# A change to a kernel

A Trainium2 kernel in raw Bass. Each change is traced through the code before it is run; then its result is given, and at the end why.

## The inputs

From the reference program:

~~~python
kernel_name = 'mk_conv_preact_d1_conv_nhwc384_839e98'
_drawn_inputs = setup_inputs
def setup_inputs(seed: int = 0):
    np.random.seed(seed)
    _w = jnp.asarray
    def _rec_inputs():
        import jax
        import jax.numpy as jnp
        _gk = jax.random.key(seed)
        x = -0.000357 + 1 * jax.random.normal(jax.random.fold_in(_gk, 1), (16, 56, 56, 384), jnp.float32)
        return x
    x = _rec_inputs()
    def _L0_conv_setup():
        import jax, jax.numpy as jnp
        import numpy as np
        WS = 7
        HEADS = 12
        HEAD_DIM = 32
        EMBED = 384
        SHIFTED = True
        DISP = WS // 2
        N = WS * WS
        NEG = float('-inf')
        def _shift_masks():
            ul = np.zeros((N, N), np.float32)
            ul[-DISP * WS:, :-DISP * WS] = NEG
            ul[:-DISP * WS, -DISP * WS:] = NEG
            lr = np.zeros((WS, WS, WS, WS), np.float32)
            lr[:, -DISP:, :, :-DISP] = NEG
            lr[:, :-DISP, :, -DISP:] = NEG
            lr = lr.reshape(N, N)
            return (ul, lr)
        def _rel_indices():
            idx = np.array([[x, y] for x in range(WS) for y in range(WS)])
            rel = idx[None, :, :] - idx[:, None, :] + WS - 1
            return rel
        key = jax.random.key(seed)
        k1, k2, k3, k4, k5 = jax.random.split(key, 5)
        B, H, W = (16, 56, 56)
        x = jax.random.normal(k1, (B, H, W, EMBED), jnp.float32)
        w_qkv = jax.random.normal(k2, (3 * HEADS * HEAD_DIM, EMBED), jnp.float32) * 0.02
        pos_emb = jax.random.normal(k3, (2 * WS - 1, 2 * WS - 1), jnp.float32)
        w_out = jax.random.normal(k4, (EMBED, HEADS * HEAD_DIM), jnp.float32) * 0.02
        b_out = jax.random.normal(k5, (EMBED,), jnp.float32) * 0.02
        return {'x': x, 'w_qkv': w_qkv, 'pos_emb': pos_emb, 'w_out': w_out, 'b_out': b_out}
    _L0_conv_all = _L0_conv_setup()
    _L0_conv_in = {k: v for k, v in _L0_conv_all.items() if k in ('w_qkv', 'pos_emb', 'w_out', 'b_out', )}
    del _L0_conv_all
    return {
        "x": x,
        "L0_conv_w_qkv": _L0_conv_in["w_qkv"],
        "L0_conv_pos_emb": _L0_conv_in["pos_emb"],
        "L0_conv_w_out": _L0_conv_in["w_out"],
        "L0_conv_b_out": _L0_conv_in["b_out"],
    }
def setup_inputs(seed=0):
    import zlib
    import numpy as np
    out = dict(_drawn_inputs(seed))
    spreads = {}
    factors = {'L0_conv_b_out': 2.851}
    for name, (base, spread) in spreads.items():
        noise = np.random.default_rng([zlib.crc32(name.encode()), seed]).standard_normal(out[name].shape)
        drawn = base * np.exp(spread * noise) if base else spread * noise
        out[name] = jnp.asarray(drawn.astype(out[name].dtype))
    for name, factor in factors.items():
        out[name] = (out[name] * factor).astype(out[name].dtype)
    return out
~~~

## The kernel

This version passes the check below. Parts that the changes do not touch are left out, as marked.

~~~python
from contextlib import ExitStack
from dataclasses import dataclass
import numpy as np
import concourse.bass as bass
from concourse import mybir
B, H, W, C = 16, 56, 56, 384
WS, HEADS, HD = 7, 12, 32
DISP = WS // 2
N = WS * WS
NW = W // WS
ROWS = B * (H // WS)
PAIRS = NW // 2
PT = 2 * N
RT = NW * N
HH = HEADS // 2
PAD = 64
KC = C // 128
GROUPS = 32
GC = C // GROUPS
EPS = 1e-5
TALL = WS - DISP
BIG = 1e30
SP_, SLABS, ST = 112, 4, 7
HALVES = 2 * SLABS
IMG_ROWS = H // WS
LAST = ROWS // 2 - 1
CONSTS = [("ident", 128), ("perm_in", 2 * PT), ("perm_out", 128), ("flip", 128), ("mask_rows", 512),
# ... lines 28 to 33 left out
CONST_COLS = _at
BIAS_ROWS, MASK_ROWS, MAX_ROWS = (0, 64), (49, 50, 51, 125, 126), (52, 113)
def place(kind, r, wc):
    if kind == 0:
        return r * 2 * WS + wc
    return wc * TALL + r if r < TALL else 2 * WS * TALL + wc * DISP + (r - TALL)
# ... lines 40 to 59 left out
    for at in BIAS_ROWS:
# ... lines 61 to 64 left out
    for at in MAX_ROWS:
# ... lines 66 to 90 left out
def need(eng, sem, value):
    if isinstance(value, int) and value <= 0:
        return
    eng.wait_ge(sem, value)
FILL = [([("q", 0)], [("k", 0)], [("q", 1)]),
# ... lines 96 to 98 left out
ROW_UNITS = [("q", 0), ("k", 0), ("q", 1), ("k", 1), ("q", 2), ("k", 2), ("x", 0), ("v", 0), ("x", 1), ("v", 1), ("x", 2),
             ("v", 2), ("v", 3)]
STAT_KINDS = ("mean", "var")
FZ_MEAN, FZ_SPREAD, FZ = 6, 8, 21
MEAN_STEPS, ROOT_STEPS = FZ_SPREAD - 2, FZ - FZ_SPREAD - 1
SCALES_MADE, BS_MADE, SC_MADE = 6, 13, 17
LEAD = 4
BN_SPREAD, BN_EARLY = [5, 0, 0, 3, 5, 0, 0, 3], [6, 6, 5, 7, 0, 0, 0, 0]
BN_WAITING = [8, 0, 0, 0, 8, 0, 0, 0], [8, 0, 0, 0, 0, 0, 0, 0]
PARTS = IMG_ROWS // 2
STAT_PART = PARTS - 2
@dataclass(frozen=True)
class Tick:
# ... lines 112 to 114 left out
    def n(self):
        return self.image * PARTS + self.part
    @property
    def known(self):
        return isinstance(self.image, int)
    @property
    def first(self):
        return self.known and self.n == 0
    @property
    def last(self):
        return self.known and self.n == LAST
    @property
    def measures(self):
        return not (self.known and self.image == B - 1)
    @property
    def finishes(self):
        return self.part == STAT_PART and self.measures
    @property
    def back(self):
        return Tick(self.image, self.part - 1) if self.part else Tick(self.image - 1, PARTS - 1)
    @property
    def ahead_image(self):
        return self.image + (self.part + 1) // PARTS
CHUNKS, OVER, SHARE = RT // 128, RT % 128, 128 // (RT % 128)
IN_IMAGE = H // WS
XB, XB_AHEAD, BIAS_AHEAD = 8, 6, 2
STEPS = PAIRS * ROWS + 6
def chunk_at(t):
    row, p = divmod(t, PAIRS)
    row, part = {2: (row - 1, 0), 3: (row - 1, 1), 0: (row - 2, 2), 1: (row - 2, CHUNKS)}[p]
    if not 0 <= row < ROWS or part == CHUNKS and row % SHARE != SHARE - 1:
        return None
    return row, part
CHUNK_STEPS = [t for t in range(STEPS) if chunk_at(t)]
CHUNK_INDEX = {chunk_at(t): o for o, t in enumerate(CHUNK_STEPS)}
def chunks_before(t):
    return sum(u < t for u in CHUNK_STEPS)
def pieces(row, part):
    if part == CHUNKS:
        half = OVER * IN_IMAGE
        return [(half * i, half * i + half, row // IN_IMAGE + i + 1 - SHARE // IN_IMAGE, None) for i in range(SHARE // IN_IMAGE)]
    image, r = divmod(row, IN_IMAGE)
    out, top, a, b = [], (WS * r + DISP) * W, part * 128, part * 128 + 128
    cut = H * W - top
    if a < cut:
        out.append((0, min(b, cut) - a, image, top + a))
    if b > cut:
        out.append((max(a, cut) - a, 128, image, max(a, cut) - cut))
    return out
def moved(o):
    return 16 * sum(len(pieces(*chunk_at(CHUNK_STEPS[i]))) for i in range(o % XB, o + 1, XB))
def step_units(tk, k):
    first, second, third = ([u for u in part if u[0] != "x" or not tk.last] for part in FILL[k % 4])
    return first, second, [("mean", 0)] * (k == 4 and tk.finishes) + [("var", 0)] * (k == 5 and tk.finishes) + third
def units_in(tk, ks=range(8)):
    return [u for k in ks for part in step_units(tk, k) for u in part]
PRO_UNITS = 12 + 2 + 2 + 3 + 13
IMAGE_UNITS = sum(len(units_in(Tick(0, part))) for part in range(PARTS))
def units_before(tk):
    return PRO_UNITS + tk.image * IMAGE_UNITS + sum(len(units_in(Tick(tk.image, part))) for part in range(tk.part))
def unit_at(tk, k, kind, i):
    return len(units_in(tk, range(k))) + units_in(tk, [k]).index((kind, i))
def x_before(tk, k):
    return [(k - 1, u, c) for u, c in units_in(tk, [k - 1]) if u == "x"] if k else []
assert not any(u == "x" for u, _ in units_in(Tick(0, 0), [7]))
X_TICK = [next(k for k in range(4) if ("x", c) in units_in(Tick(0, 0), [k])) for c in range(KC)]
ROW_FIRST = PRO_UNITS - 13
def v_unit(tk, odd, p):
    if tk.first and odd == 0:
        return ROW_FIRST + ROW_UNITS.index(("v", p))
    k, by = (0 if odd else 4) + (2 if p < 2 else 3), tk if odd else tk.back
    return units_before(by) + unit_at(by, k, "v", p)
def build(nc, x, w_qkv, pos, w_out, b_out, const, y):
    fp32, f16, bf16, i32 = mybir.dt.float32, mybir.dt.float16, mybir.dt.bfloat16, mybir.dt.int32
    ALU, ACT, AX = mybir.AluOpType, mybir.ActivationFunctionType, mybir.AxisListType
    RMAX = bass.bass_isa.ReduceOp.max
    xt = x.rearrange("b h (e s) c -> b (h e) s c", s=SLABS * ST)
    ctx = ExitStack()
    with ctx:
        def sb(name, shape, dt):
            return ctx.enter_context(nc.sbuf_tensor(name, shape, dt))
        def sem(name):
            return ctx.enter_context(nc.semaphore(name))
        cst = sb("cst", [128, CONST_COLS], fp32)
        def const_of(name, rows=128):
            a, b = CONST_AT[name]
            return cst[0:rows, a:b]
# ... lines 202 to 206 left out
        with nc.sbuf_tensor("wnat", [128, 9, C], fp32) as wnat:
# ... lines 208 to 269 left out
        ps_sa = ctx.enter_context(nc.psum_tensor("ps_sa", [128, 2, 512], fp32))
        ps_st = ctx.enter_context(nc.psum_tensor("ps_st", [128, 2, 512], fp32))
        ps_pv = ctx.enter_context(nc.psum_tensor("ps_pv", [128, 512], fp32))
        ps_post = ctx.enter_context(nc.psum_tensor("ps_post", [128, 512], fp32))
        ps_pj = [ctx.enter_context(nc.psum_tensor(f"ps_pj{i}", [128, 512], fp32)) for i in range(2)]
# ... lines 275 to 292 left out
        s_pj = sem("unit_in_psum")
        s_pjr = sem("unit_taken")
        s_hi = sem("high_part_written")
        s_xh = sem("x_high_written")
        s_xl = sem("x_low_written")
        s_xb = sem("residual_made")
        s_sa = sem("scores_in_psum")
# ... lines 300 to 305 left out
        s_tc = sem("shift_rows_taken")
        s_rb = sem("shift_rows_spread")
        s_st = sem("transposed_scores_in_psum")
        s_ph = sem("probabilities_high")
        s_pl = [sem("probabilities_low_first"), sem("probabilities_low_second")]
        s_pv = sem("attended_in_psum")
# ... lines 312 to 319 left out
        K_LOW, K_HIGH, Q_HIGH, Q_LOW = range(4)
        STACK = 12 * 16
        LOADS = (2 * 3 + 4) * 16
        def weight_bank(u):
            return (ps_pj[0], ps_pj[1], ps_post, ps_pv, ps_st[:, 0, :], ps_st[:, 1, :])[u % 6]
        def unit_count(tk, k, kind, i):
            return units_before(tk) + unit_at(tk, k, kind, i) + 1
        def hi_index(tk, k, kind, i):
            before = 10 + 20 * tk.n + 10 * (k // 4)
            return before + [u for u in ROW_UNITS if u[0] != "x"].index((kind, i))
        def x_units(tk, k, c):
            return 6 + 6 * tk.n + 3 * (k // 4) + c
        def x_free(tk, odd):
            if tk.first and not odd:
                return ROW_FIRST + ROW_UNITS.index(("v", PAIRS - 1)) + 1
            return unit_count(tk if odd else tk.back, 3 if odd else 7, "v", PAIRS - 1)
# ... lines 336 to 348 left out
                pieces.append((k * na, split, dram[bass.ds(row_a, na), 0:DISP, :].rearrange("r c f -> c r f")))
                pieces.append((split, split + k * nb, dram[bass.ds(row_b, nb), c0:W, :].rearrange("r c f -> c r f")))
                pieces.append((split + k * nb, PT, dram[bass.ds(row_b, nb), 0:DISP, :].rearrange("r c f -> c r f")))
            for a, b, d in pieces:
                eng.dma_start(tile_of[a:b], d).then_inc(sems, 16)
        x_flat, y_flat = (a.rearrange("b h w c -> b (h w) c") for a in (x, y))
        def chunk_of(dram, image, token, n):
            if token is None:
                top = (WS * IN_IMAGE + DISP - 1) % H
                return dram[image, top:H:WS, W - OVER:W, :]
            return (x_flat if dram is x else y_flat)[image, token:token + n, :]
        def attended_parts(at, row, p):
            to = at[:, row % 2, :, :].rearrange("p c (r w) -> p c r w", w=W)
            from_ = at_out[:, :, 0:PT].rearrange("p c (r w) -> p c r w", w=2 * WS)
            first = 2 * WS * p + DISP
            n = min(2 * WS, W - first)
            parts = [(to[:, :, :, first:first + n], from_[:, :, :, 0:n])]
            if n < 2 * WS:
                parts.append((to[:, :, :, 0:2 * WS - n], from_[:, :, :, n:2 * WS]))
            return parts
        def over_columns(row):
            image, r = divmod(row, IN_IMAGE)
            at = OVER * (IN_IMAGE * (image % (SHARE // IN_IMAGE)) + (r + 1) % IN_IMAGE)
            return slice(at, at + OVER)
        def rows_of(tk, odd):
            first = 2 * WS * tk.part + WS * odd
            after = 2 * WS * ((tk.part + 1) % PARTS) if odd else first + WS
            return tk.image, first + DISP, after
        def ahead(tk):
            return Tick(tk.ahead_image, (tk.part + 1) % PARTS)
        def bias_kind(tk, odd, pair):
            edge = 1 if pair == PAIRS - 1 else 0
            return (2 if odd and tk.part == PARTS - 1 else 0) + edge
        block = ctx.enter_context(nc.Block())
        @block.sync
        def _(sp):
            def slab(img, s, b):
                sp.dma_start(sx[:, b, :, :], xt[img, :, s * ST:(s + 1) * ST, :]).then_inc(s_slab[b], 16)
            slab(0, 0, 0)
            sp.dma_start(wnat[:, :, :], w_qkv.rearrange("(a p) c -> p a c", p=128)).then_inc(s_const, 16)
            slab(0, 1, 1)
            sp.dma_start(wonat[:, :, :], w_out.rearrange("(a p) c -> p a c", p=128)).then_inc(s_const, 16)
            sp.dma_start(cst[:, :], const[:, :]).then_inc(s_const, 16)
            sp.dma_start(brow[:, :], b_out.rearrange("(a c) -> a c", a=1)).then_inc(s_const, 16)
            def load_row(tk, odd):
                at = rows_of(tk, odd)
                for p in range(PAIRS):
                    load_pair(sp, xs[:, odd, p, :], s_load[odd], p, at)
            load_row(Tick(0, 0), 0)
            load_row(Tick(0, 0), 1)
            for s in range(2, SLABS):
                sp.wait_ge(s_bn, s - 1)
                slab(0, s, s % 2)
            sp.wait_ge(s_bn, SLABS - 1)
            slab(1, 0, 0)
            sp.wait_ge(s_bn, SLABS)
            slab(1, 1, 1)
            def reach(sem, value):
                if not (isinstance(value, int) and value <= 0):
                    sp.wait_ge(sem, value)
                    sp.sem_inc(s_reached, 1)
            def stack_row(b, done_units, free):
                reach(s_pjr, done_units)
                reach(s_st, free)
                for part, (kp, qp) in enumerate(((K_HIGH, Q_HIGH), (K_HIGH, Q_LOW), (K_LOW, Q_HIGH))):
                    to = slice(32 * part, 32 * part + 32)
                    for g in range(4):
                        sp.dma_start(stack[to, b, g, :, :, :],
                                     qk[32 * g:32 * g + 32, kp:qp + 1:qp - kp, :, :]).then_inc(s_stack[b], 16)
            stack_row(0, ROW_FIRST + ROW_UNITS.index(("k", KC - 1)) + 1, 0)
            def reload(tk, j):
                odd, p = j // 4, j % 4
                if tk.last:
                    return
                if p == 0:
                    reach(s_pj, ROW_FIRST + 13 if tk.first and odd else
                          (ROW_FIRST if tk.first else unit_count(tk.back, 4 * odd + X_TICK[2], "x", 2)))
                load_pair(sp, xs[:, odd, p, :], s_load[odd], p, rows_of(ahead(tk), odd))
            for j in range(LEAD):
                reload(Tick(0, 0), j)
            def step(tk):
                n = tk.n
                for k in range(8):
                    odd, p, t = k // 4, k % 4, 8 * n + k
                    if k == 5 and tk.measures:
                        reach(s_bn, SLABS + 1 + n)
                        slab_at = ((tk.part + 2) % PARTS) * ST
                        img = (tk.image + (tk.part + 2) // PARTS + 1) & (B - 1)
                        sp.dma_start(sx[:, n % 2, :, :], xt[img, :, slab_at:slab_at + ST, :]).then_inc(s_slab[n % 2], 16)
                    store(t)
                    load_chunk(t + XB_AHEAD)
                    if p == 1 and not (tk.last and odd):
                        stack_row(1 - odd, unit_count(tk, 4 * odd + 1, "k", 2), 8 * n + 4 * odd)
                    if not (tk.last and k + LEAD >= 8):
                        reload(tk if k + LEAD < 8 else ahead(tk), (k + LEAD) % 8)
            def load_chunk(t):
                if not chunk_at(t):
                    return
                o = chunks_before(t)
                if o >= XB:
                    reach(s_store[o % XB], moved(o - XB))
                for a, b, image, token in pieces(*chunk_at(t)):
                    sp.dma_start(xb[a:b, o % XB, :], chunk_of(x, image, token, b - a)).then_inc(s_dense[o % XB], 16)
            def store(t):
                if not chunk_at(t):
                    return
                o = chunks_before(t)
                reach(s_fin, o + 1)
                for a, b, image, token in pieces(*chunk_at(t)):
                    sp.dma_start(chunk_of(y, image, token, b - a), xb[a:b, o % XB, :]).then_inc(s_store[o % XB], 16)
            def image(m):
                for part in range(PARTS):
                    step(Tick(m, part))
            for m in range(B):
                image(m)
            for t in range(8 * (LAST + 1), STEPS):
                store(t)
                load_chunk(t + XB_AHEAD)
            for o in range(len(CHUNK_STEPS) - XB, len(CHUNK_STEPS)):
                sp.wait_ge(s_store[o % XB], moved(o))
        @block.gpsimd
        def _(pool):
            nc.gpsimd.memset(bn[:, :], 0.0).then_inc(s_init, 1)
            nc.gpsimd.memset(xh[:, :, :, :, :], 0.0).then_inc(s_init, 1)
            nc.gpsimd.memset(xl[:, :, :, :, :], 0.0).then_inc(s_init, 1)
            nc.gpsimd.memset(vh[:, :, :, :, :], 1.0).then_inc(s_init, 1)
            nc.gpsimd.memset(ph[:, :, :], 0.0).then_inc(s_init, 1)
            nc.gpsimd.memset(pl[:, :, :], 0.0).then_inc(s_init, 1)
            pool.wait_ge(s_init, 5)
            for w in range(2):
                nc.gpsimd.memset(ph[:, :, w * PAD + N:(w + 1) * PAD], 1.0).then_inc(s_init, 1)
            pool.wait_ge(s_pre, 3)
            nc.gpsimd.partition_all_reduce(gmax[:, :], amax[:, :], 128, RMAX).then_inc(s_gmax, 1)
            def x_low(unit, index, slot, b, c, used):
                pool.wait_ge(s_pjr, unit)
                pool.wait_ge(s_xh, index + 1)
                need(pool, s_pj, used)
                nc.gpsimd.tensor_tensor(xl[:, b, c, :, 0:N], xn[:, slot, :, :], xh[:, b, c, :, 0:N],
                                        ALU.subtract).then_inc(s_xl, 1)
            def residual(t):
                if not chunk_at(t):
                    return
                o = chunks_before(t)
                pool.wait_ge(s_dense[o % XB], moved(o))
                nc.gpsimd.tensor_tensor(xb[:, o % XB, :], xb[:, o % XB, :], bout[:, :], ALU.add).then_inc(s_xb, 1)
            for c in range(KC):
                x_low(ROW_FIRST - KC + c + 1, c, c, 0, c, 0)
            for c in range(KC):
                x_low(ROW_FIRST + ROW_UNITS.index(("x", c)) + 1, KC + c, c, 1, c, 0)
            pool.wait_ge(s_pjr, 14)
            def split_probabilities(t, spread):
                pool.wait_ge(s_rb, spread)
                pool.wait_ge(s_ph, t + 1)
                need(pool, s_pv, t)
                nc.gpsimd.tensor_tensor(pl[PAD:, :, PAD:PAD + N], pf[PAD:, :, :], ph[PAD:, :, PAD:PAD + N],
                                        ALU.subtract).then_inc(s_pl[1], 1)
            def x_lows(tk, k):
                for at, kind, c in x_before(tk, k):
                    odd = at // 4
                    x_low(unit_count(tk, at, kind, c), x_units(tk, at, c), c, odd, c, x_free(tk, odd))
            def step(tk):
                n = tk.n
                for k in range(8):
                    t = 8 * n + k
                    pool.wait_ge(s_tc, t + 1)
                    need(pool, s_st, t)
                    nc.gpsimd.tensor_tensor(
                        rb[:, :, :, :], tq[:, :, :].unsqueeze(2).broadcast_to([128, 2, HH, N]),
                        const_of("own_head").unsqueeze(1).unsqueeze(3).broadcast_to([128, 2, HH, N]),
                        ALU.mult).then_inc(s_rb, 1)
                    if not (tk.first and k < 1):
                        split_probabilities(t - 1, t + 1)
                        pool.wait_ge(s_pl[1], t)
                    if not (tk.last and k >= 4):
                        x_lows(tk, k)
                    residual(t + BIAS_AHEAD)
            def image(m):
                for part in range(PARTS):
                    step(Tick(m, part))
            for m in range(B):
                image(m)
            split_probabilities(8 * (LAST + 1) - 1, 8 * (LAST + 1))
            pool.wait_ge(s_pl[1], 8 * (LAST + 1))
            for t in range(8 * (LAST + 1), STEPS):
                residual(t + BIAS_AHEAD)
        @block.scalar
        def _(act):
            act.wait_ge(s_init, 1)
            row = 2 * WS - 1
            for r in range(WS):
                windows = bass.AP(pos.tensor, r * row, [[1, WS], [row, WS], [1, WS]])
                for at in (0, 64):
                    q = at + r * WS
                    act.dma_start(bn[q:q + WS, :].rearrange("p (r c) -> p r c", r=WS), windows).then_inc(s_const, 16)
            act.wait_ge(s_pre, SCALES_MADE)
            u = 0
            for kind in ("w", "o"):
                for c in range(KC):
                    for a in range(3 if kind == "w" else 1):
                        hi_ = wh if kind == "w" else woh
                        s = sg[:, 0:1] if kind == "w" else sg[:, 1:2]
                        act.wait_ge(s_pj, u + 1)
                        nc.scalar.activation(hi_[:, c, a * C:(a + 1) * C], weight_bank(u)[:, 0:C], ACT.Copy,
                                             scale=s).then_inc(s_cast, 1)
                        u += 1
            def high(unit, kind, i, b, p_free, stack_sem, stack_need, bank):
                act.wait_ge(s_pj, unit)
                if kind == "v":
                    need(act, s_pv, p_free)
                    nc.scalar.activation(vh[:, b, i, :, 0:HD], ps_pj[bank][:, 0:C].rearrange("p (h d) -> p h d", h=HEADS),
                                         ACT.Copy).then_inc(s_hi, 1)
                else:
                    need(act, stack_sem, stack_need)
                    nc.scalar.activation(qk[:, K_HIGH if kind == "k" else Q_HIGH, i, :], ps_pj[bank][:, 0:RT],
                                         ACT.Copy).then_inc(s_hi, 1)
            def x_high(unit, slot, b, c, used):
                act.wait_ge(s_pjr, unit)
                need(act, s_pj, used)
                nc.scalar.activation(xh[:, b, c, :, 0:N], xn[:, slot, :, :], ACT.Copy).then_inc(s_xh, 1)
            act.wait_ge(s_init, 8)
            for c in range(KC):
                x_high(ROW_FIRST - KC + c + 1, c, 0, c, 0)
            u = ROW_FIRST
            for kind, i in ROW_UNITS:
                if kind == "x":
                    x_high(u + 1, i, 1, i, 0)
                else:
                    high(u + 1, kind, i, 0, 0, None, 0, u % 2)
                u += 1
            def units(tk, k, part):
                base, n = units_before(tk), tk.n
                odd = k // 4
                for kind, i in step_units(tk, k)[part]:
                    j = unit_at(tk, k, kind, i)
                    if kind not in STAT_KINDS and kind != "x":
                        high(base + j + 1, kind, i, 1 - odd, 8 * n + 4 * odd - 4 + i + 1,
                             s_stack[odd], STACK * (n + 1), j % 2)
            def x_highs(tk, k):
                for at, kind, c in x_before(tk, k):
                    odd = at // 4
                    x_high(unit_count(tk, at, kind, c), c, odd, c, x_free(tk, odd))
            def step(tk):
                for k in range(8):
                    t = 8 * tk.n + k
                    if not (tk.first and k < 1):
                        probabilities(t - 1)
                    if k % 4 == 3 and t > 3:
                        keep_over(t - 4)
                    if not (tk.first and k < 3):
                        attended_high(t - 3)
                    if not (tk.last and k >= 4):
                        units(tk, k, 0)
                    shift_rows(t)
                    if not (tk.first and k < 1):
                        probabilities_high(t - 1)
                    if not (tk.last and k >= 4):
                        x_highs(tk, k)
                        units(tk, k, 1)
                        units(tk, k, 2)
            def attended_high(t):
                row, p = divmod(t, PAIRS)
                act.wait_ge(s_at, t + 1)
                if row >= 2:
                    act.wait_ge(s_out, CHUNK_INDEX[row - 2, CHUNKS - 1] + 1)
                for to, from_ in attended_parts(ath, row, p):
                    ins = nc.scalar.activation(to, from_, ACT.Copy)
                ins.then_inc(s_ah, 1)
            def keep_over(t):
                row = t // PAIRS
                act.wait_ge(s_al, t + 1)
                if row >= SHARE:
                    act.wait_ge(s_out, CHUNK_INDEX[row // SHARE * SHARE - 1, CHUNKS] + 1)
                for over, of in ((overh, ath), (overl, atl)):
                    ins = nc.scalar.activation(over[:, :, over_columns(row)], of[:, row % 2, :, RT - OVER:RT], ACT.Copy)
                ins.then_inc(s_over, 1)
            def shift_rows(t):
                act.wait_ge(s_tp, t + 1)
                need(act, s_rb, t)
                nc.scalar.activation(tq[:, :, :], rows_out, ACT.Copy).then_inc(s_tc, 1)
            def probabilities(t):
                act.wait_ge(s_st, t + 1)
                for w in range(2):
                    need(act, s_pl[w], t)
                nc.scalar.activation(pf[:, :, :].rearrange("p (a h) n -> p a (h n)", a=2), ps_st[:, :, 0:HH * N], ACT.Exp,
                                     scale=sc[:, 0:1])
            def probabilities_high(t):
                need(act, s_pv, t)
                for w in range(2):
                    rows = slice(w * PAD, (w + 1) * PAD)
                    e = nc.scalar.activation(
                        ph[rows, :, w * PAD:w * PAD + N].rearrange("p (a h) n -> p a h n", a=2),
                        ps_st[rows, :, 0:HH * N].rearrange("p a (h n) -> p a h n", h=HH), ACT.Exp, scale=sc[rows, 0:1])
                e.then_inc(s_ph, 1)
            act.wait_ge(s_pre, SC_MADE)
            def image(m):
                for part in range(PARTS):
                    step(Tick(m, part))
            for m in range(B):
                image(m)
            end = 8 * (LAST + 1)
            probabilities(end - 1)
            attended_high(end - 3)
            probabilities_high(end - 1)
            attended_high(end - 2)
            attended_high(end - 1)
            keep_over(end - 1)
        @block.vector
        def _(dve):
            made = [0]
            def pre(ins):
                made[0] += 1
                ins.then_inc(s_pre, 1)
                dve.wait_ge(s_pre, made[0])
            def measure(slab_slot, groups, done, b=0):
                for g in groups:
                    last = nc.vector.bn_stats(st6[:, slab_slot, g, :], sx[:, b, :, g * GC:(g + 1) * GC])
                if done:
                    last.then_inc(s_bn, 1)
            nc.vector.memset(ps_sa[:, :, :], 0.0).then_inc(s_zero, 1)
            for s in range(2):
                dve.wait_ge(s_slab[s], 16)
                measure(s, range(GROUPS), True, s)
            dve.wait_ge(s_const, 16 * (4 + 2 * WS))
            nc.vector.tensor_reduce(amax[:, 0:1], wnat[:, :, :], AX.XY, ALU.max, apply_absolute_value=True).then_inc(s_pre, 1)
            nc.vector.tensor_reduce(amax[:, 1:2], wonat[:, :, :], AX.XY, ALU.max, apply_absolute_value=True).then_inc(s_pre, 1)
            nc.vector.tensor_reduce(amax[:, 2:3], bn[:, :], AX.X, ALU.max, apply_absolute_value=True).then_inc(s_pre, 1)
            made[0] = 3
            dve.wait_ge(s_gmax, 1)
            pre(nc.vector.tensor_scalar(gmax[:, 0:2], gmax[:, 0:2], 2.0 ** -20, None, ALU.max))
            pre(nc.vector.tensor_scalar(p2[:, 0:2].bitcast(i32), gmax[:, 0:2].bitcast(i32), 0x7F800000, None, ALU.bitwise_and))
            pre(nc.vector.reciprocal(sg[:, 0:2], p2[:, 0:2]))
            pre(nc.vector.scalar_tensor_tensor(sc[:, 0:1], p2[:, 0:1], HD ** -0.5, p2[:, 0:1], ALU.mult, ALU.mult))
            pre(nc.vector.scalar_tensor_tensor(sc[:, 1:2], sg[:, 0:1], HD ** 0.5, sg[:, 0:1], ALU.mult, ALU.mult))
            pre(nc.vector.tensor_tensor(sc[:, 2:3], p2[:, 0:1], p2[:, 1:2], ALU.mult))
            pre(nc.vector.tensor_scalar(gmax[:, 2:3], gmax[:, 2:3], sc[:, 1:2], 2.0 ** -60, ALU.mult, ALU.max))
            pre(nc.vector.tensor_scalar(p2[:, 2:3].bitcast(i32), gmax[:, 2:3].bitcast(i32), 0x7F800000, None, ALU.bitwise_and))
            pre(nc.vector.reciprocal(sg[:, 2:3], p2[:, 2:3]))
            pre(nc.vector.tensor_scalar(bs[:, :], bn[:, :], sc[:, 1:2], None, ALU.mult))
            assert made[0] == BS_MADE
            pre(nc.vector.tensor_scalar(bd[:, :], bs[:, :], sg[:, 2:3], None, ALU.mult))
            pre(nc.vector.tensor_copy(bhi[:, :], bd[:, :]))
            pre(nc.vector.tensor_tensor(blo[:, :], bd[:, :], bhi[:, :], ALU.subtract))
            pre(nc.vector.tensor_copy(bt[:, :, :].rearrange("p a b -> p (a b)"), const_of("mask_rows")))
            for w in range(2):
# ... lines 693 to 720 left out
            def stat_sums():
                nc.vector.tensor_reduce(red1[:, :], st6[:, :, :, 1:5:3].rearrange("p s g e -> p g s e"), AX.XY,
                                        ALU.add).then_inc(s_fz, 1)
                nc.vector.tensor_reduce(red2[:, :], st6[:, :, :, 2:6:3].rearrange("p s g e -> p g s e"), AX.XY,
                                        ALU.add).then_inc(s_fz, 1)
            def stat_mean(unit, bank):
                dve.wait_ge(s_pj, unit)
                nc.vector.tensor_copy(meanb[:, :], ps_pj[bank][:, 0:GROUPS]).then_inc(s_pjr, 1)
# ... lines 729 to 748 left out
            def stat_var(unit, bank):
                dve.wait_ge(s_pj, unit)
                nc.vector.tensor_scalar(varb[:, :], ps_pj[bank][:, 0:GROUPS], EPS, None, ALU.add).then_inc(s_pjr, 1)
                dve.wait_ge(s_pjr, unit)
                nc.vector.tensor_scalar(rs1[:, :].bitcast(i32), varb[:, :].bitcast(i32), 1, None,
                                        ALU.logical_shift_right).then_inc(s_fz, 1)
# ... lines 755 to 786 left out
            def x_norm(unit, bank, index, slot, img, c):
                dve.wait_ge(s_pj, unit)
                need(dve, s_xh, index - KC + 1)
                need(dve, s_xl, index - KC + 1)
                nc.vector.tensor_scalar(xn[:, slot, :, :].rearrange("p w n -> p (w n)"), ps_pj[bank][:, 0:RT],
                                        coef[:, img, c:c + 1], coef[:, img, KC + c:KC + c + 1],
                                        ALU.subtract, ALU.mult).then_inc(s_pjr, 1)
            def low(bank, hi, kind, i, b, p_free, stack_sem, stack_need):
                dve.wait_ge(s_hi, hi)
                if kind == "v":
                    need(dve, s_pv, p_free)
                    nc.vector.tensor_tensor(vl[:, b, i, :, :], ps_pj[bank][:, 0:C].rearrange("p (h d) -> p h d", h=HEADS),
                                            vh[:, b, i, :, 0:HD], ALU.subtract).then_inc(s_pjr, 1)
                else:
                    need(dve, stack_sem, stack_need)
                    hp, lp = (K_HIGH, K_LOW) if kind == "k" else (Q_HIGH, Q_LOW)
                    nc.vector.tensor_tensor(qk[:, lp, i, :], ps_pj[bank][:, 0:RT], qk[:, hp, i, :],
                                            ALU.subtract).then_inc(s_pjr, 1)
# ... lines 805 to 818 left out
            def units(tk, k, part):
                base, odd, n = units_before(tk), k // 4, tk.n
                for kind, i in step_units(tk, k)[part]:
                    j = unit_at(tk, k, kind, i)
                    if kind == "x":
                        if i == 0:
                            dve.wait_ge(s_fz, FZ * (tk.ahead_image + 1))
                        x_norm(base + j + 1, j % 2, x_units(tk, k, i), i, tk.ahead_image, i)
                    elif kind == "mean":
                        stat_mean(base + j + 1, j % 2)
                    elif kind == "var":
                        stat_var(base + j + 1, j % 2)
                    else:
                        low(j % 2, hi_index(tk, k, kind, i) + 1, kind, i, 1 - odd,
                            8 * n + 4 * odd - 4 + i + 1, s_stack[odd], STACK * (n + 1))
            def logits(t, tk, k):
                dve.wait_ge(s_sa, t + 1)
                bias = bc[:, bias_kind(tk, k // 4, k % 4), :]
                nc.vector.tensor_tensor(lg[:, :, :, :], ps_sa[:, :, 0:HH * N].rearrange("p a (h n) -> p a h n", h=HH),
                                        bias.unsqueeze(1).unsqueeze(1).broadcast_to([128, 2, HH, N]),
                                        ALU.add).then_inc(s_lg, 1)
            def attended_low(t):
                row, p = divmod(t, PAIRS)
                dve.wait_ge(s_ah, t + 1)
                if row >= 2:
                    dve.wait_ge(s_out, CHUNK_INDEX[row - 2, CHUNKS - 1] + 1)
                    dve.wait_ge(s_over, row - 1)
                for (to, from_), (high, _) in zip(attended_parts(atl, row, p), attended_parts(ath, row, p)):
                    ins = nc.vector.tensor_tensor(to, from_, high, ALU.subtract)
                ins.then_inc(s_al, 1)
            def maxima(t, k):
                dve.wait_ge(s_lg, t + 1)
                nc.vector.tensor_reduce(mx[:, k % 2, :], lg[:, :, :, :].rearrange("p a h n -> p (a h) n"), AX.X,
                                        ALU.max).then_inc(s_mx, 1)
            def maxima_by_window(t, k):
                dve.wait_ge(s_mx, t + 1)
                nc.vector.tensor_tensor(
                    mw[:, :, :, :], mx[:, k % 2, :].rearrange("p (a h) -> p a h", a=2).unsqueeze(2).broadcast_to([128, 2, 2, HH]),
                    const_of("window").unsqueeze(1).unsqueeze(3).broadcast_to([128, 2, 2, HH]), ALU.mult).then_inc(s_mw, 1)
            def max_columns(part):
                at = MAX_ROWS[part]
                return mt[:, :, at:at + 2 * HH].rearrange("p a (w h) -> p a w h", w=2)
            def maxima_high(t):
                dve.wait_ge(s_mw, t + 1)
                need(dve, s_tp, t)
                nc.vector.tensor_copy(max_columns(0), mw[:, :, :, :]).then_inc(s_mh, 1)
            def maxima_low(t):
                dve.wait_ge(s_mh, t + 1)
                nc.vector.tensor_tensor(max_columns(1), mw[:, :, :, :], max_columns(0), ALU.subtract).then_inc(s_ml, 1)
            def invert(t):
                dve.wait_ge(s_pv, t + 1)
                nc.vector.reciprocal(rv[:, :], pv_out[:, :, HD]).then_inc(s_rv, 1)
            def normalize(t):
                dve.wait_ge(s_rv, t + 1)
                need(dve, s_at, t)
                nc.vector.tensor_tensor(av[:, :, :], pv_out[:, :, 0:HD], rv[:, :].unsqueeze(2).broadcast_to([128, HEADS, HD]),
                                        ALU.mult).then_inc(s_av, 1)
            def output(t):
                if not chunk_at(t):
                    return
                o = chunks_before(t)
                dve.wait_ge(s_out, o + 1)
                dve.wait_ge(s_xb, o + 1)
                nc.vector.scalar_tensor_tensor(xb[:, o % XB, :], ps_post[:, 0:C], sc[:, 2:3], xb[:, o % XB, :],
                                               ALU.mult, ALU.add).then_inc(s_fin, 1)
            def split_probabilities(t):
                dve.wait_ge(s_ph, t + 1)
                need(dve, s_pv, t)
                nc.vector.tensor_tensor(pl[0:PAD, :, 0:N], pf[0:PAD, :, :], ph[0:PAD, :, 0:N],
                                        ALU.subtract).then_inc(s_pl[0], 1)
            def step(tk):
# ... lines 890 to 892 left out
                def measure_next(count, done):
                    if count:
                        measure((tk.part + 1) % PARTS, range(done, done + count), done + count == GROUPS, (n + 1) % 2)
                    return done + count
                steps = iter([(stat_after_mean, i) for i in range(MEAN_STEPS)] + [(stat_root, i) for i in range(ROOT_STEPS)])
                def between(since=4):
                    if not tk.finishes or k < since:
                        return
                    f, i = next(steps, (None, 0))
                    if f:
                        if f is stat_after_mean and i == 0:
                            dve.wait_ge(s_pjr, unit_count(tk, 4, "mean", 0))
                        f(tk.image + 1, FZ * (tk.image + 1), i)
                for k in range(8):
# ... lines 907 to 916 left out
                    maxima_low(t)
                    if not (tk.first and k < 3):
                        attended_low(t - 3)
                    if not (tk.last and k >= 4):
                        units(tk, k, 0)
                    if not (tk.first and k < 2):
                        invert(t - 2)
                    if not (tk.first and k < 2):
                        normalize(t - 2)
                    if tk.measures and k == 0:
                        dve.wait_ge(s_slab[(n + 1) % 2], 16 * (3 + (n + 1) // 2))
                    if tk.measures:
                        measured = measure_next(waiting_at[k], measured)
                    if not (tk.last and k >= 4):
                        units(tk, k, 1)
                    if tk.measures:
# ... lines 933 to 935 left out
                    between(5)
                    if not (tk.first and k < 1):
                        split_probabilities(t - 1)
                    if not (tk.last and k >= 4):
                        units(tk, k, 2)
                    between()
                    between()
            def image(m):
                for part in range(PARTS):
                    step(Tick(m, part))
            for m in range(B):
                image(m)
            end = 8 * (LAST + 1)
            attended_low(end - 3)
            invert(end - 2)
            normalize(end - 2)
            output(end)
            split_probabilities(end - 1)
            attended_low(end - 2)
            invert(end - 1)
            normalize(end - 1)
            output(end + 1)
            attended_low(end - 1)
            for t in range(end + 2, STEPS):
                output(t)
        @block.tensor
        def _(pe):
            mm = nc.tensor.matmul
            def bank_free(unit):
                need(pe, s_pjr, unit - 2)
            pe.wait_ge(s_const, 16 * (4 + 2 * WS))
            u = 0
            for kind in ("w", "o"):
                for c in range(KC):
                    for a in range(3 if kind == "w" else 1):
                        need(pe, s_pjr, u + 1 - 6)
                        for i in range(3):
                            src = wnat[:, 3 * a + i, :] if kind == "w" else wonat[:, i, :]
                            m = nc.tensor.transpose(weight_bank(u)[:, i * 128:(i + 1) * 128], src[:, c * 128:(c + 1) * 128], ident)
                        m.then_inc(s_pj, 1)
                        u += 1
            bank_free(u + 1)
            pe.wait_ge(s_pre, BS_MADE)
            mm(ps_pj[u % 2][:, 0:N], const_of("flip", N), bs[0:N, :], start=True, stop=True).then_inc(s_pj, 1)
            u += 1
            bank_free(u + 1)
            mm(ps_pj[u % 2][:, 0:C], const_of("ones", 1), brow[:, :], start=True, stop=True).then_inc(s_pj, 1)
            u += 1
            def stat_unit(kind, unit, bank, fz):
                bank_free(unit)
                pe.wait_ge(s_fz, fz)
                mm(ps_pj[bank][:, 0:GROUPS], const_of("mean_of", SP_), (red1 if kind == "mean" else red4)[:, :],
                   start=True, stop=True).then_inc(s_pj, 1)
            stat_unit("mean", u + 1, u % 2, 2)
            stat_unit("var", u + 2, (u + 1) % 2, FZ_MEAN)
            u += 2
            def x_unit(unit, bank, b, c, loaded):
                bank_free(unit)
                pe.wait_ge(s_load[b], loaded)
                for p in range(PAIRS):
                    m = nc.tensor.transpose(ps_pj[bank][:, p * PT:(p + 1) * PT], xs[:, b, p, c * 128:(c + 1) * 128],
                                            perm_in[:, 1 if p == PAIRS - 1 else 0, :])
                m.then_inc(s_pj, 1)
            def project_unit(unit, bank, kind, i, b, x_ready):
                bank_free(unit)
                pe.wait_ge(s_xh, x_ready)
                pe.wait_ge(s_xl, x_ready)
                for c in range(KC):
                    for n_, (xa, wa) in enumerate(((xh, wh), (xh, wl), (xl, wh))):
                        on = dict(start=c == 0 and n_ == 0, stop=c == KC - 1 and n_ == 2)
                        if kind == "v":
                            m = mm(ps_pj[bank][:, 0:C], xa[:, b, c, 2 * i:2 * i + 2, :].rearrange("p w n -> p (w n)"),
                                   wa[:, c, 2 * C:3 * C], **on)
                        else:
                            o = (C if kind == "k" else 0) + i * 128
                            m = mm(ps_pj[bank][:, 0:RT].rearrange("p (w n) -> p w n", w=NW), wa[:, c, o:o + 128],
                                   xa[:, b, c, :, 0:N], **on)
                m.then_inc(s_pj, 1)
            for c in range(KC):
                x_unit(u + 1, u % 2, 0, c, LOADS)
                u += 1
            for kind, i in ROW_UNITS:
                if kind == "x":
                    x_unit(u + 1, u % 2, 1, i, LOADS)
                else:
                    project_unit(u + 1, u % 2, kind, i, 0, KC)
                u += 1
            def units(tk, k, part):
                base, odd, n = units_before(tk), k // 4, tk.n
                for kind, i in step_units(tk, k)[part]:
                    j = unit_at(tk, k, kind, i)
                    if kind == "x":
                        x_unit(base + j + 1, j % 2, odd, i, LOADS * (n + 2))
                    elif kind in STAT_KINDS:
                        stat_unit(kind, base + j + 1, j % 2, FZ * (tk.image + 1) + (2 if kind == "mean" else FZ_MEAN))
                    else:
                        project_unit(base + j + 1, j % 2, kind, i, 1 - odd, 6 * n + 6 + 3 * odd)
            def score_blocks(out, b, p, hh, transposed, **flags):
                for hi in range(HH):
                    c, g = divmod(hh * HH + hi, 4)
                    for w in range(2):
                        cols = slice((2 * p + w) * N, (2 * p + w + 1) * N)
                        k_, q_ = stack[0:96, b, g, 0, c, cols], stack[0:96, b, g, 1, c, cols]
                        a, r = (k_, q_) if transposed else (q_, k_)
                        m = mm(out[w * PAD:w * PAD + N, hh, hi * N:(hi + 1) * N], a, r, **flags)
                return m
            def scores(t, tk, k):
                odd, p, n = k // 4, k % 4, tk.n
                if p == 0:
                    pe.wait_ge(s_stack[odd], STACK * (n + 1))
                need(pe, s_lg, t)
                need(pe, s_tc, t)
                for hh in range(2):
                    m = score_blocks(ps_sa, odd, p, hh, False, start=True, stop=True)
                m.then_inc(s_sa, 1)
            def shift_rows(t):
                pe.wait_ge(s_ml, t + 1)
                need(pe, s_tc, t)
                for hh in range(2):
                    m = mm(rows_out[:, hh, :], mt[:, hh, :], eb[:, :], start=True, stop=True)
                m.then_inc(s_tp, 1)
            def transposed_scores(t, tk, k):
                odd, p = k // 4, k % 4
                pe.wait_ge(s_rb, t + 1)
                need(pe, s_ph, t)
                kind = bias_kind(tk, odd, p)
                for hh in range(2):
                    for w in range(2):
                        rows = slice(w * PAD, (w + 1) * PAD)
                        mm(ps_st[rows, hh, 0:HH * N], bt[:, kind, rows], rb[:, hh, :, :].rearrange("p h n -> p (h n)"),
                           start=True, stop=False, skip_group_check=True)
                for hh in range(2):
                    m = score_blocks(ps_st, odd, p, hh, True, start=False, stop=True, skip_group_check=True)
                m.then_inc(s_st, 1)
            def attend(t, tk, k):
                odd, p = k // 4, k % 4
                for w in range(2):
                    pe.wait_ge(s_pl[w], t + 1)
                pe.wait_ge(s_pjr, v_unit(tk, odd, p) + 1)
                need(pe, s_av, t)
                for h in range(HEADS):
                    out, v = pv_out[:, h, :], vh[:, odd, p, h, :]
                    mm(out, ph[:, h, :], v, start=True, stop=False, skip_group_check=True)
                    mm(out[:, 0:HD], ph[:, h, :], vl[:, odd, p, h, :], start=False, stop=False, skip_group_check=True)
                    m = mm(out, pl[:, h, :], v, start=False, stop=True, skip_group_check=True)
                m.then_inc(s_pv, 1)
            def transpose_attended(t):
                pe.wait_ge(s_av, t + 1)
                need(pe, s_fin, chunks_before(t + 3))
                for c in range(KC):
                    m = nc.tensor.transpose(at_out[:, c, :],
                                            av[:, 4 * c:4 * c + 4, :].rearrange("p h d -> p (h d)"), perm_out)
                m.then_inc(s_at, 1)
            def project_out(t):
                if not chunk_at(t):
                    return
                row, part = chunk_at(t)
                pe.wait_ge(s_al, min(t - 2, PAIRS * ROWS))
                need(pe, s_fin, chunks_before(t))
                if part == CHUNKS:
                    pe.wait_ge(s_over, row + 1)
                for c in range(KC):
                    if part == CHUNKS:
                        high, low = overh[:, c, :], overl[:, c, :]
                    else:
                        high, low = (a[:, row % 2, c, part * 128:part * 128 + 128] for a in (ath, atl))
                    for n_, (a, w) in enumerate(((high, woh), (high, wol), (low, woh))):
                        m = mm(ps_post[:, 0:C], a, w[:, c, :], start=c == 0 and n_ == 0, stop=c == KC - 1 and n_ == 2)
                m.then_inc(s_out, 1)
            def back(tk, k, lag):
                return (tk, k - lag) if k >= lag else (tk.back, k - lag + 8)
            def step(tk):
                for k in range(8):
                    t = 8 * tk.n + k
                    if not (tk.first and k < 1):
                        transposed_scores(t - 1, *back(tk, k, 1))
                    scores(t, tk, k)
                    if not (tk.last and k >= 4):
                        units(tk, k, 0)
                    if not (tk.first and k < 3):
                        transpose_attended(t - 3)
                    if not (tk.first and k < 2):
                        attend(t - 2, *back(tk, k, 2))
                    shift_rows(t)
                    if not (tk.last and k >= 4):
                        units(tk, k, 1)
                    project_out(t)
                    if not (tk.last and k >= 4):
                        units(tk, k, 2)
            def image(m):
                for part in range(PARTS):
                    step(Tick(m, part))
            pe.wait_ge(s_init, 8)
            pe.wait_ge(s_zero, 1)
            pe.wait_ge(s_bias, 7)
            for m in range(B):
                image(m)
            end = 8 * (LAST + 1)
            transposed_scores(end - 1, Tick(B - 1, PARTS - 1), 7)
            transpose_attended(end - 3)
            attend(end - 2, Tick(B - 1, PARTS - 1), 6)
            project_out(end)
            transpose_attended(end - 2)
            attend(end - 1, Tick(B - 1, PARTS - 1), 7)
            project_out(end + 1)
            transpose_attended(end - 1)
            for t in range(end + 2, STEPS):
                project_out(t)
def kernel(x, L0_conv_w_qkv, L0_conv_pos_emb, L0_conv_w_out, L0_conv_b_out):
    import concourse.bacc as bacc
    from concourse.bass_utils import run_bass_kernel_spmd
    arrays = {"x": x, "w_qkv": L0_conv_w_qkv, "pos": L0_conv_pos_emb, "w_out": L0_conv_w_out,
              "b_out": L0_conv_b_out, "tables": constants()}
    arrays = {f"in_{k}": np.ascontiguousarray(v) for k, v in arrays.items()}
    nc = bacc.Bacc("TRN2", target_bir_lowering=False, num_devices=1)
    args = [nc.dram_tensor(k, a.shape, mybir.dt.from_np(a.dtype), kind="ExternalInput").ap() for k, a in arrays.items()]
    out = nc.dram_tensor("out", (B, H, W, C), mybir.dt.float32, kind="ExternalOutput").ap()
    build(nc, *args, out)
    r = run_bass_kernel_spmd(nc, [arrays], core_ids=[0])
    return r.results[0]["out"]
~~~

## The check

Each version is built for the chip and then run in the instruction-level simulator with its race detector on. The run must end, and the outputs must be finite and agree with the reference within bounds. A version can fail by a data race, a semaphore race, a deadlock, NaN or inf, wrong values, a read of memory that it has not written, or a refusal by the build. The simulator fills memory that was never written with NaN and refuses most reads of bytes that still belong to an earlier tile. The race detector takes semaphore waits and drains, with what follows from them, as order. Queue order serves between TensorE's matmuls and transposes, except in the row-tile case below; on another engine it does not order a compute instruction's write after an earlier compute instruction's read, whatever the distance. It also counts as data races, when nothing orders them, two engines on one PSUM bank and 32-partition quadrant, reads included; two matmuls from different row tiles of one tiling mode into one bank and quadrant; and two Pool instructions in which different Q7 cores both read or both write the same 16 partitions, the cores being counted from each operand's start partition. A wait on an engine's compute instruction covers its earlier compute instructions. Most reads of SBUF or PSUM bytes last written under another tensor's name are refused, padding included.

## Change 1, to the kernel above

~~~diff
--- before.py
+++ after.py
@@ -516,10 +516,14 @@
                         rb[:, :, :, :], tq[:, :, :].unsqueeze(2).broadcast_to([128, 2, HH, N]),
                         const_of("own_head").unsqueeze(1).unsqueeze(3).broadcast_to([128, 2, HH, N]),
                         ALU.mult).then_inc(s_rb, 1)
+                    last = k % 4 == 3
+                    if last and not (tk.last and k >= 4):
+                        pool.wait_ge(s_rb, t + 1)
+                        x_lows(tk, k)
                     if not (tk.first and k < 1):
                         split_probabilities(t - 1, t + 1)
                         pool.wait_ge(s_pl[1], t)
-                    if not (tk.last and k >= 4):
+                    if not last and not (tk.last and k >= 4):
                         x_lows(tk, k)
                     residual(t + BIAS_AHEAD)
             def image(m):
@@ -1110,10 +1114,10 @@
                     if not (tk.first and k < 1):
                         transposed_scores(t - 1, *back(tk, k, 1))
                     scores(t, tk, k)
+                    if not (tk.first and k < 3):
+                        transpose_attended(t - 3)
                     if not (tk.last and k >= 4):
                         units(tk, k, 0)
-                    if not (tk.first and k < 3):
-                        transpose_attended(t - 3)
                     if not (tk.first and k < 2):
                         attend(t - 2, *back(tk, k, 2))
                     shift_rows(t)
~~~

### Trace

1. The hunks.
- Hunk 1a (Pool `step`): for k = 3, 7, adds `pool.wait_ge(s_rb, t + 1)` and moves `x_lows(tk, k)` ahead of `split_probabilities(t - 1, t + 1)`. Touches xl, xn, xh, s_pjr, s_xh, s_pj, s_xl, s_rb.
- Hunk 1b: the old `x_lows` call stays for the other k.
- Hunk 2 (PE `step`): `transpose_attended(t - 3)` moves ahead of `units(tk, k, 0)`. Touches av, at_out, ps_pj, s_av, s_fin, s_at.

2. Hunk 2, can the earlier transpose deadlock? It waits on `s_av >= t-2` and `s_fin >= chunks_before(t)`. s_av reaches t-2 at `normalize(t-3)`, in DVE step t-1. What DVE issues before it waits on PE work of step t-1 or earlier: `units(tk, k-1, 0)`, `invert(t-3)` on `attend(t-3)`. s_fin needs `output` for chunk steps below t, whose `project_out` is in PE step t-1 or earlier. The step-loop call of `output` is left out. None of the printed waits needs PE `units(tk, k, 0)` of step t, so no cycle forms.

3. Hunk 2, who reads what the transpose overwrites? at_out is read by `attended_high(t-4)` on ScalarE and `attended_low(t-4)` on DVE, both in step t-1. The transpose must come after both.
- `attended_low(t-4)` waits `s_ah >= t-3`, which covers the ScalarE read.
- In DVE step t-1 the printed order is `attended_low(t-4)`, units, `invert(t-3)`, `normalize(t-3)`. The last increments s_av to t-2.
- A wait on a compute instruction covers that engine's earlier compute instructions, so `pe.wait_ge(s_av, t + 1)` inside the transpose closes both reads without the unit's waits.
- With t = 8: the transpose of 5 waits s_av >= 6, given by normalize(5) after attended_low(4).

4. If at_out shares ps_post (definition left out), the reader `output` is ordered by `need(pe, s_fin, chunks_before(t + 3))`, which moves with the function.

5. Does any reader rely on s_at covering `units(tk, k, 0)`? The s_at waiters are `attended_high` and `normalize`, which touch at_out, ath, av, pv_out and rv. Unit results are awaited through s_pj in `high`, `x_norm`, and through s_hi in `low`. The units now inherit more waits, not fewer, and the transpose loses only `bank_free`, s_xh, s_xl and s_load, none of which concerns av or at_out.

6. Hunk 1, can `x_lows` at k = 3 deadlock ahead of `split_probabilities(t-1)`? It handles x units of step k-1 = 2, if FILL has one there (rows of FILL left out).
- `s_pjr >= unit`: `x_norm` in DVE step t-1, after the PE unit of step t-1. PE step t-1 needs from Pool s_rb = t-1 and s_pl[1] = t-2, both already given.
- `s_xh >= index+1`: `x_highs(tk, k)` in ScalarE step t, after `probabilities_high(t-1)`. That waits `s_pv >= t-1`, from `attend(t-2)` in PE step t, needing s_pl[1] >= t-1, given in Pool step t-1.
- `s_pj >= x_free`: for tk.n = 1, k = 3, odd = 0 this is the count of ("v", 3) at `tk.back`, k = 7, long issued. For k = 7, odd = 1 it is ("v", 3) at k = 3 of the same tick, four steps back. For k = 3 of the first tick it lies in the prologue. On the last tick k = 7 is skipped by the guard.
- s_pl[1] = t is first needed by `attend(t-1)` in PE step t+1 and `probabilities(t)` in ScalarE step t+1, so nothing x_low waits on needs it. The earlier ScalarE items of step t (`keep_over`, `attended_high(t-3)`, `units` 0, `shift_rows(t)`) depend on PE step t only.

7. Neighbours on Pool. The Trainium skill, GPSIMD Engine Reference, warns that consecutive Pool instructions are no barrier between Q7 cores, and the check counts cores from each operand's start partition.
- The split starts at partition 64 (`pl[PAD:]`, `pf[PAD:]`, `ph[PAD:]`), so its cores are shifted. It used to be fenced by `s_rb >= t+1` before and `s_pl[1] >= t` after.
- New order at k = 3: rb write, wait s_rb, x_low, split. The split now follows x_low with no wait on s_xl: its waits are s_rb, s_ph >= t and s_pv >= t-1.
- Could those waits imply x_low has finished? s_ph = t comes from ScalarE before `x_highs`. s_pv = t-1 comes from `attend(t-2)`, whose preceding `project_unit` waits s_xl >= 6n+6+3·odd. At k = 3 that is 6n+6, while this x_low brings s_xl to 6n+7+c. At k = 7 it is 6n+9 against 6n+10+c. Neither covers it.
- x_low covers partitions 0-127, with partitions 64-79 on core 4. The split serves 64-79 from core 0. Both read and both write those partitions, unordered.
- This differs from the base, where the split is the only Pool instruction fenced on both sides. The added `wait_ge(s_rb)` orders rb before x_low, not x_low before the split.

8. Does an x unit sit at k % 4 == 2? The printed FILL[0] holds no x. The assert excludes k = 7, so FILL[3] holds none. The three x units lie in FILL[1] and FILL[2]. The ROW_UNITS order interleaves x with v0 and v1, which `v_unit` places at k = 2, so x units at k = 2 are likely, though those lines are left out.

9. Weighing. Hunk 2 closes on `pe.wait_ge(s_av, t + 1)`, and no deadlock appears. The unordered pair x_low and split on shifted Q7 cores matches the stated Pool rule, first at t = 3. A data race is expected.

Verdict before the run: it fails with a data race (chance of passing: 25 in 100).

### Result

The version failed with a data race.

~~~text
RaceCondition: Serialization hazard (Pool instruction with Q7 core 4 reading SBUF partitions 64-79 then Pool instruction with Q7 core 0 reading SBUF partitions 64-79): the earlier instruction is Pool instruction #30 and engine Pool is only synchronized with Pool instructions through #29 when the current instruction issues; two Q7 cores both reading, or both writing, the same 16 SBUF partitions at the same time can corrupt data and hang the Pool engine (seen on trn2 hardware). Make the Pool engine wait for the earlier instruction's completion before it issues the current one.
Earlier instruction:
I-6278 :  PL TensorTensor wait:S[unit_in_psum]>=32 out=[dt.float16@xl_set+1024:[[3072, 128], [64, 8], [1, 49]]] in=[dt.float32@xn_set+784:[[1176, 128], [1, 392]], dt.float16@xh_set+1024:[[3072, 128], [64, 8], [1, 49]]] op=AluOpType.subtract  update:S[x_low_written]++1
Current instruction:
I-6282 :  PL TensorTensor wait:S[attended_in_psum]>=2 out=[dt.float16@pl_set+98368:[[1536, 64], [128, 12], [1, 49]]] in=[dt.float32@pf_set+37632:[[588, 64], [1, 588]], dt.float16@ph_set+98368:[[1536, 64], [128, 12], [1, 49]]] op=AluOpType.subtract  update:S[probabilities_low_second]++1
~~~

## Trying a fix

Step 7 found this fault. Instruction #30 is the k = 3 `x_low` for c = 2 in core 4; the current one is the split, core 0, on partitions 64-79, with order known through #29 only. Pool must await `s_xl` between them.

~~~diff
--- before.py
+++ after.py
@@ -521,4 +521,6 @@
                         pool.wait_ge(s_rb, t + 1)
                         x_lows(tk, k)
+                        for at, _, c in x_before(tk, k):
+                            pool.wait_ge(s_xl, x_units(tk, at, c) + 1)
                     if not (tk.first and k < 1):
                         split_probabilities(t - 1, t + 1)
~~~

For tk.n = 0, k = 3 and c = 2 the wait is `s_xl >= 9`, exactly the count after that `x_low`, so the split starts after it. The loop is empty where the last tick has no x units, so no count is out of reach. The split now depends on `x_low` completing, but step 6 finds nothing there that needs this split. The left-out lines of DVE and of the PSUM layout remain a risk for hunk 2. Chance of passing: 88 in 100.

The patched version passed the check.

The run confirms that the added wait cures the race and that hunk 2 passes with it; neither hunk was tested alone, and the patched version was not run on a chip. At k = 3 and 7 the split can no longer overlap the moved `x_low`; the move itself stays. For the other k, `x_lows` still follows the `s_pl[1]` wait, so no other printed place needs mending.

## Why change 1 failed

The rule comes from the check: two Q7 cores may not both read or both write the same 16 partitions unordered. In the original kernel `x_lows` stood after `pool.wait_ge(s_pl[1], t)`, and the next split waited on an rb write issued after `x_low`, which covered it.

The message says that such a pair can corrupt data and hang the Pool engine, as seen on trn2; this kernel was not run on a chip.

The trace in hindsight. The trace's forecast of a data race was right, by the real cause. Steps 7 and 9 decided it. One clause of step 6 is false: the earlier ScalarE items do not depend on PE step t only, since `keep_over` waits on s_al from the Vector engine and `shift_rows` on s_rb from Pool. Both counts are given in step t-1, so the conclusion that no deadlock forms stands. Step 6 also leaves out the `s_xl` counts that `project_unit` and `x_norm` await from Pool; these were given in earlier steps. In step 7 it is false that the split is the base's only Pool instruction fenced on both sides: at t = 2 the rb write comes right after the `s_pl[1]` wait and is followed by the `s_rb` wait. The forecast does not turn on that. Step 8 rested on left-out FILL rows; the message settles it, since offsets xl+1024 = 2 × 512 and xn+784 = 2 × 392 show the c = 2 unit, which at t = 3 `x_before` takes from k = 2. Steps 2 and 4 leaned on the unprinted `output` call and at_out definition; the patched version keeps the TensorE reorder and passed, so it holds in the simulator beside the mended Pool order.

To carry over. When a Pool instruction is moved, look for other Pool instructions with a different start partition such that both read, or both write, some of the same partitions. Between the two there must be a wait that implies the earlier one's completion, directly, through a later Pool instruction or through another engine, or an explicit drain of Pool, even when they share no tensor.
